# A change to a kernel

A Trainium2 kernel in raw Bass. Each change is traced through the code before it is run; then its result is given, and at the end why.

## The inputs

From the reference program:

~~~python
kernel_name = 'mk_metaformer_d1_conv_nchw256_r4_a9059a'
~~~

The reference program's inputs, by name, type and shape:

~~~text
x: float32 [32, 64, 16, 16]
L0_conv_weight: float32 [64, 1, 3, 3]
L0_conv_bias: float32 [64]
L0_conv_scl_in: float32 [64]
L0_conv_srarh_shift: float32 [64]
L0_conv_pad_fill = 0.0
L0_ffn_W_gat: float32 [64, 16]
L0_ffn_att_src: float32 [4, 4]
L0_ffn_att_dst: float32 [4, 4]
L0_ffn_b_gat: float32 [16]
L0_ffn_ln_gamma: float32 [16]
L0_ffn_ln_beta: float32 [16]
L0_ffn_W1: float32 [4, 64, 128]
L0_ffn_b1: float32 [4, 128]
L0_ffn_W2: float32 [4, 128, 64]
L0_ffn_b2: float32 [4, 64]
L0_ffn_edge_index: int32 [2, 262144]
~~~

## The kernel

This version passes the check below. Parts that the changes do not touch are left out, as marked.

~~~python
import concourse.bass as bass
from concourse import mybir
from contextlib import ExitStack
F32 = mybir.dt.float32
BF16 = mybir.dt.bfloat16
I32 = mybir.dt.int32
I16 = mybir.dt.int16
ALU = mybir.AluOpType
ACT = mybir.ActivationFunctionType
AX = mybir.AxisListType
P = 128
B, C, S = 32, 64, 256
SIDE = 16
NODES = B * S
# ... lines 15 to 36 left out
GT = 32
NG = 17
NT = 520
ROWS = 88
NM = NT // 8
NTB = ROWS * XB
NPAIR = -(-NM // 2)
RUNS = GT // 8
HT = HEADS * GT
# ... lines 46 to 55 left out
RING, BREATH = 3, 8
# ... lines 57 to 105 left out
def last_tile(r):
    return min((r + 1) * BANK // STEP + DRIFT // STEP - 1, NT - 1)
# ... lines 108 to 110 left out
    it = m // RUNS - 2
    return it if m % RUNS >= 2 else it - 1
def build(nc, A, out):
    ctx = ExitStack()
    with ctx:
# ... lines 116 to 122 left out
        dst_d = dram("dst_d", [NG * GT * P], I16)
# ... lines 124 to 203 left out
        rhs = sb("rhs", [P, GT, SPLITS, PART], BF16)
# ... lines 205 to 209 left out
        gathered = [sb(f"gath{n}", [P, GT, ROW]) for n in range(RING)]
        head_rows = sb("head_rows", [P, HEADS, GT])
        scans = sb("scans", [HT, 5, P])
        adsb = [sb(f"adsb{n}", [P, CH], BF16) for n in range(RUNS)]
        vals = sb("vals", [P, GT, PART])
        rest = sb("rest", [P, GT, PART])
        relbase = vals[:, :, :].rearrange("p t n -> p (t n)")[:, 0:NTB].bitcast(I32)
        low16 = scans[0:ROWS, :, :].rearrange("p a n -> p (a n)")[:, 0:WIDE // 2].bitcast(I16)
        high16 = gathered[RING - 1][0:ROWS, :, :].rearrange("p t n -> p (t n)")[:, 0:WIDE // 2].bitcast(I16)
        accsb = [sb(f"accsb{n}", [SPLITS * PART, CH]) for n in range(2)]
        gsum = sb("gsum", [P, TB2, PART])
        hist_sb = sb("hist_sb", [LH, LW + 1])
        hist_row = sb("hist_row", [LH, LW])
        zero16 = sb("zero16", [QUAD, CH], BF16)
        rowblk = sb("rowblk", [P, NM])
        ident16 = sb("ident16", [P, P], BF16)
        b2s = sb("b2s", [GROWS, SPLITS, 2, C], BF16)
        cnt = sb("cnt", [P, 2, BLOCKS])
        brow = sb("brow", [P, ROW])
        flags = sb("flags", [P, 9])
        junk = sb("junk", [P, 3, 16])
        bad_f = sb("bad_f", [P, 2])
        bad_i = sb("bad_i", [1, 1], I32)
        ident = sb("ident", [P, P])
        blockmean = sb("blockmean", [P, P])
        centring = sb("centring", [P, P])
        ones = sb("ones", [P, P])
        halves = sb("halves", [P, 2])
        onesrow = ones[0:1, :]
        iota_i = rest[:, :, :].rearrange("p t n -> p (t n)")[:, 0:T2W].bitcast(I32)
        iota16 = sb("iota16", [P, T2W], I16)
        iotaf = sb("iotaf", [P, 2 * P])
        part_i = sb("part_i", [P, 8], I32)
        part_f = sb("part_f", [P, 7])
        pick = sb("pick", [P, P + GT - 5], BF16)
        fold = sb("fold", [P, PART])
        turn_mask = sb("turn_mask", [GROWS, JN])
        node_i = sb("node_i", [P, BLOCKS], I32)
        node_f = sb("node_f", [P, BLOCKS])
        w3 = sb("w3", [P, 9])
        chan = sb("chan", [P, 3])
        half_s = sb("half_s", [P, 4])
        pow_i = sb("pow_i", [P, 2], I32)
        pad_i = sb("pad_i", [P, 2], I32)
        pad_t = sb("pad_t", [P, 6], I32)
        pad_f = sb("pad_f", [P, 2])
        signs_i = sb("signs_i", [P, 8], I32)
        signs = sb("signs", [P, LOG_ROWS])
        flips = sb("flips", [P, LOG_ROWS])
        wgat = sb("wgat", [P, 2, HE])
        w1 = sb("w1", [P, 2, EXP, P])
        b1 = sb("b1", [P, EXP])
        w2 = sb("w2", [P, EXP, C])
        b2 = sb("b2", [GROWS, 2, C])
        rowc = sb("rowc", [P, 5, HE])
        cst = sb("cst", [P, 8])
        eps = cst[:, 0:3]
        c_half, c_magic, c_unmagic, c_low = (cst[:, n:n + 1] for n in range(3, 7))
        grow = sb("grow", [P, ROW])
        gst = sb("gst", [P, GST])
        gnew = sb("gnew", [P, GST])
        gcol = sb("gcol", [P, 2], I32)
        gdst = sb("gdst", [P, 1])
        AT8 = 0
        SORTED = 0
        ROWS_AT = [keys[0]] + [keys[1]] * (LOG_ROWS - 1)
        OTHER = 1 - SORTED
        cols_x = [keys[n][:, W9:W9 + WIDE] for n in range(2)]
        COLS_AT = [cols_x[n % 2] for n in range(LOG_ROWS)]
        spare = [keys[0][:, WIDE:W9], keys[1][:, WIDE:W9], keys[0][:, W9 + WIDE:COLS]]
        kd = keys[OTHER][0:HEADS * GT, 0:NG * P // 2].bitcast(I16).rearrange("p (g i) -> p g i", i=P)
        dst16 = keys[OTHER][0:ROWS, NG * P // 2:NG * P // 2 + WIDE // 2].bitcast(I16)
        dst32 = keys[SORTED][0:ROWS, W9:W9 + WIDE].bitcast(I32)
        ab = [keys[n][:, 0:BLOCKS * PART].rearrange("p (x n) -> p x n", n=PART) for n in range(2)]
        tr_in = ctx.enter_context(nc.psum_tensor("tr_in", [P, 1024], F32))
        tr_out = ctx.enter_context(nc.psum_tensor("tr_out", [P, 1024], F32))
        psum = [None] * 4 + [ctx.enter_context(nc.psum_tensor(f"ps{n}", [P, 512], F32)) for n in range(4, 8)]
        ps_centre, ps_var, ps_conv = psum[4:7]
        ps_h = ps_var
        acc = [[bank[0:SPLITS * PART, a * CH:(a + 1) * CH] for a in range(2)] for bank in (tr_in, tr_out)]
        ps_ad, ps_row, ps_gate, ps_ex = psum[4:8]
        hist_ps = ps_ex
        last_banks = (ps_row, ps_ad, ps_gate)
        spread_i = keys[0][0:GROWS, BLOCKS * PART:COLS].bitcast(BF16).rearrange("p (k m) -> p k m", k=KH)
        names = ("edges_in x_in conv_in chan_in pad_in gat_in rows_in w1_in b1_in w2_in b2_in consts pool made taps_made dve act "
                 "signs_ready shifts_ready keys_out cols_out cols_in rows_back blocks_sorted sorted_ready ranked "
                 "ln1_centred ln1_squared ln1_var ln1_std ln1_scale spread_ready padded_ready conv_done acc_out wrapped scaled "
                 "wrap_ready floor_ready shift_ready x1_ready ln2_centred ln2_squared ln2_ready h_done h_used vtok_std "
# ... lines 298 to 304 stand in the diff
        s = {n: sem(n) for n in names}
        block = ctx.enter_context(nc.Block())
        @block.sync
        def _(sp):
            for n in range(2):
                sp.dma_start(keys[n][:, :].bitcast(I32), A["edge_index"][n].rearrange("(p t) -> p t", p=P)) \
                  .then_inc(s["edges_in"], 16)
            xv = A["x"].rearrange("(c h b) k i j -> h b k c (i j)", h=2, b=2)
            for h in range(2):
                for n in range(2):
                    sp.dma_start(x_sb[h * C:(h + 1) * C, :].rearrange("p (c b s) -> p b c s", b=2, s=S)[:, n], xv[h][n]) \
                      .then_inc(s["x_in"], 16)
            for h in range(2):
                rows = slice(h * C, (h + 1) * C)
                sp.dma_start(w3[rows, :], A["weight"].rearrange("c a i j -> c (a i j)")).then_inc(s["conv_in"], 16)
                for n, name in enumerate(("bias", "scl_in", "srarh_shift")):
                    sp.dma_start(chan[rows, n:n + 1], A[name].rearrange("(c a) -> c a", a=1)).then_inc(s["chan_in"], 16)
            sp.dma_start(pad_i[:, :], A["pad"].bitcast(I32).rearrange("(a n) -> a n", a=1).broadcast_to([P, 2])) \
              .then_inc(s["pad_in"], 16)
            sp.wait_ge(s["consts"], 1)
            for h in range(2):
                rows = slice(h * C, (h + 1) * C)
                sp.dma_start(wgat[rows, h, :], A["W_gat"]).then_inc(s["gat_in"], 16)
                sp.dma_start(w1[rows, h, :, :], A["W1"].rearrange("e c n -> c e n")).then_inc(s["w1_in"], 16)
            for n, name in enumerate(("att_src", "att_dst")):
                sp.dma_start(rowc[:, n, :], A[name].rearrange("(a h) e -> a (h e)", a=1).broadcast_to([P, HE])) \
                  .then_inc(s["rows_in"], 16)
            for n, name in enumerate(("b_gat", "ln_gamma", "ln_beta")):
                sp.dma_start(rowc[:, 2 + n, :], A[name].rearrange("(a n) -> a n", a=1).broadcast_to([P, HE])) \
                  .then_inc(s["rows_in"], 16)
            with nc.allow_non_contiguous_dma(reason="small weights"):
                sp.dma_start(b1[:, :], A["b1"].rearrange("e n -> n e")).then_inc(s["b1_in"], 16)
            sp.dma_start(w2[:, :, :], A["W2"].rearrange("e n c -> n e c")).then_inc(s["w2_in"], 16)
            for n in range(SPLITS * 2 * JN):
                sp.dma_start(b2[n * EXP:(n + 1) * EXP, n // JN % 2, :], A["b2"]).then_inc(s["b2_in"], 16)
            state_rows = state_d.rearrange("(p t) r -> p (t r)", p=P)
            sp.wait_ge(s["state_zero"], 1)
            sp.dma_start(state_rows, zero_rows).then_inc(s["state_clear"], 16)
            sp.wait_ge(s["table_ready"], 1)
            sp.dma_start(rows_d.rearrange("(p t) r -> p (t r)", p=P), table[:, :, :].rearrange("p t r -> p (t r)")) \
              .then_inc(s["rows_out"], 16)
            sp.wait_ge(s["rows_out"], 16)
            sp.dma_start(brow[:, :], rows_d[NODES - 1:NODES, :].broadcast_to([P, ROW])).then_inc(s["brow_in"], 16)
            sp.wait_ge(s["low_ready"], 1)
            for copy, values in ((low_d, low16), (high_d, high16)):
                sp.dma_start(copy.rearrange("(p t) -> p t", p=ROWS), values).then_inc(s["low_out"], 16)
            sp.wait_ge(s["dst_ready"], 1)
            sp.dma_start(dst_d[0:NTB * P].rearrange("(p t) -> p t", p=ROWS), dst16).then_inc(s["dst_out"], 16)
            left = NG * GT * P - NTB * P
            for n in range(0, left, CH):
                sp.dma_start(dst_d[NTB * P + n:NTB * P + n + CH].rearrange("(a t) -> a t", a=1), dst16[ROWS - 1:ROWS, 0:CH]) \
                  .then_inc(s["dst_out"], 16)
            sp.wait_ge(s["dst_out"], 16 * (1 + left // CH))
            sp.wait_ge(s["low_out"], 32)
            tiles = dst_d.rearrange("(g t i) -> t g i", t=GT, i=P)
            for h in range(HEADS):
                sp.dma_start(kd[h * GT:(h + 1) * GT, :, :], tiles).then_inc(s["kd_in"], 16)
            pairs = low_d.rearrange("(j n) -> j n", n=2 * RUN)
            halves_d = high_d.rearrange("(j r h n) -> j h r n", r=2, h=2, n=BANK)
            def spread_pair(j):
                if j >= 2:
                    sp.wait_ge(s["bc_used"], j - 1)
                sp.dma_start(bcast[j % 2], pairs[j:j + 1, :].broadcast_to([P, 2 * RUN])).then_inc(s[f"bc_in{j % 2}"], 16)
                for h in range(2):
                    sp.dma_start(kblock[j % 2][h * HALF:(h + 1) * HALF, :, :],
                                 halves_d[j, h:h + 1, :, :].broadcast_to([HALF, 2, BANK])).then_inc(s[f"kb_in{j % 2}"], 16)
            sp.wait_ge(s["hist_used"], APIECES)
            for j in range(2):
                spread_pair(j)
            sp.wait_ge(s["state_clear"], 16)
            sp.wait_ge(s["bad_ready"], 1)
            bad = sp.value_load(bad_i[0:1, 0:1], min_val=0, max_val=1)
            with sp.If(bad == 1):
                for n in range(2):
                    sp.dma_start(keys[n][:, :].bitcast(I32), A["edge_index"][n].rearrange("(p t) -> p t", p=P)) \
                      .then_inc(s["g_in"], 16)
                sp.wait_ge(s["g_init"], 1)
                sp.dma_start(state_rows, G[:, :, :].rearrange("p t r -> p (t r)")).then_inc(s["g_out"], 16)
                sp.wait_ge(s["g_scat"], 16 * COLS)
            with sp.Else():
# ... lines 385 to 392 left out
            def general_sums(k):
                if k >= 1:
                    sp.wait_ge(s["gsum_used"], k)
                first, n = NODE_SPANS[k]
                sp.dma_start(gsum[:, 0:n, :], state_d.rearrange("(p t) r -> p t r", p=P)[:, first:first + n, 0:PART]) \
                  .then_inc(s["gsum_in"], 16)
# ... lines 399 to 401 left out
            for g in range(NG):
                for j in range(2 * g + 4, min(2 * g + 6, NPAIR)):
                    spread_pair(j)
                if g - 1 in NODES_AT:
                    general_sums(NODES_AT.index(g - 1) + 1)
                for slot in range(SLOTS):
                    for c, k in gates_in(g - 1, slot - 1) if slot else gates_in(g - 2, SLOTS - 1):
                        if k == KH - 1:
                            store(c)
            for c, k in gates_in(NG - 1, SLOTS - 1):
                if k == KH - 1:
                    store(c)
            store(NCH - 1)
            sp.wait_ge(s["out_done"], 16 * 2 * NCH)
        @block.gpsimd
        def _(pool):
            steps = [0]
            def settle(ins):
                steps[0] += 1
                ins.then_inc(s["pool"], 1)
                pool.wait_ge(s["pool"], steps[0])
            settle(pool.memset(wgat[:, :, :], 0.0))
            settle(pool.memset(w1[:, :, :, :], 0.0))
            settle(pool.iota(signs_i[:, 7:8], [[0, 1]], base=0, channel_multiplier=1))
            settle(pool.iota(node_i[:, :], [[P, BLOCKS]], base=0, channel_multiplier=1))
            settle(pool.iota(relbase, [[STEP, NTB]], base=0, channel_multiplier=0))
            settle(pool.memset(b2[:, :, :], 0.0))
            settle(pool.iota(part_i[:, 0:1], [[0, 1]], base=0, channel_multiplier=1))
            pool.iota(iota_i, [[1, T2W]], base=0, channel_multiplier=0).then_inc(s["consts"], 1)
            pool.wait_ge(s["consts"], 1)
            for tile in (ident, blockmean):
                settle(pool.memset(tile[:, :], 0.0))
            settle(pool.memset(ones[:, :], 1.0))
            settle(pool.memset(halves[:, :], 0.0))
            settle(pool.memset(halves[0:C, 0:1], 1.0 / C))
            settle(pool.memset(halves[C:P, 1:2], 1.0 / C))
            settle(pool.memset(blockmean[0:C, 0:C], 1.0 / C))
            settle(pool.memset(blockmean[C:P, C:P], 1.0 / C))
            settle(pool.affine_select(out=ident[:, :], in_=ident[:, :], compare_op=ALU.not_equal, fill=1.0, base=0,
                                      pattern=[[-1, P]], channel_multiplier=1))
            pool.tensor_tensor(centring[:, :], ident[:, :], blockmean[:, :], ALU.subtract).then_inc(s["made"], 1)
            pool.wait_ge(s["conv_in"], 32)
            pool.wait_ge(s["made"], 1)
            for k in range(9):
                pool.tensor_scalar(taps[:, k, :], ident[:, :], w3[:, k:k + 1], None, ALU.mult).then_inc(s["taps_made"], 1)
                pool.wait_ge(s["taps_made"], k + 1)
            pool.memset(zero_rows, 0.0).then_inc(s["state_zero"], 1)
            def wrap(c):
                a, b = qa[c % 4], qb[c % 4]
                pool.wait_ge(s["wrapped"], c + 1)
                settle(pool.tensor_tensor(b, a, b, ALU.subtract))
                settle(pool.tensor_scalar(qt, b, 0.0, None, ALU.is_lt))
                pool.tensor_tensor(a, b, qt, ALU.add).then_inc(s["wrap_ready"], 1)
                pool.wait_ge(s["wrap_ready"], c + 1)
            def floor_scaled(c):
                a, b = qa[c % 4], qb[c % 4]
                pool.wait_ge(s["scaled"], c + 1)
                settle(pool.tensor_tensor(qt, a, b, ALU.subtract))
                settle(pool.tensor_scalar(qt, qt, 0.0, None, ALU.is_lt))
                settle(pool.tensor_tensor(b, b, qt, ALU.subtract))
                pool.tensor_scalar(b, b, 32768.0, None, ALU.min).then_inc(s["floor_ready"], 1)
                pool.wait_ge(s["floor_ready"], c + 1)
            def floor_shifted(c):
                a, b = qa[c % 4], qb[c % 4]
                cs = slice(c * CH, (c + 1) * CH)
                pool.wait_ge(s["shift_ready"], c + 1)
                settle(pool.tensor_tensor(qt, a, b, ALU.subtract))
                settle(pool.tensor_scalar(qt, qt, 0.0, None, ALU.is_lt))
                settle(pool.tensor_tensor(b, b, qt, ALU.subtract))
                settle(pool.tensor_scalar(b, b, 255.0, -32.0, ALU.min, ALU.add))
                pool.tensor_tensor(x_sb[:, cs], x_sb[:, cs], b, ALU.add).then_inc(s["x1_ready"], 1)
                pool.wait_ge(s["x1_ready"], c + 1)
            for c in range(0, NCH, 2):
                for step in (wrap, floor_scaled, floor_shifted):
                    step(c)
                    step(c + 1)
            node_bound = pool.to_reg(NODES - 1)
            def gather_rows(g):
                v = g % RING
                if g >= RING:
# ... lines 482 to 491 stand in the diff
                gather_rows(g)
            pool.wait_ge(s["bad_ready"], 1)
            bad = pool.value_load(bad_i[0:1, 0:1], min_val=0, max_val=1)
            with pool.If(bad == 1):
                pool.wait_ge(s["g_idx"], 1)
                pool.wait_ge(s["g_out"], 16)
                with pool.Fori(0, COLS) as i:
                    pool.tensor_copy(gcol[:, 0:1], keys[0][:, bass.ds(i, 1)].bitcast(I32))
                    pool.tensor_copy(gcol[:, 1:2], keys[1][:, bass.ds(i, 1)].bitcast(I32))
                    pool.tensor_copy(gdst[:, :], g_dstf[:, bass.ds(i, 1)]).then_inc(s["g_col"], 1)
                    pool.wait_ge(s["g_col"], i + 1)
                    pool.sem_inc(s["g_begun"], 1)
                    pool.indirect_dma_start(out=grow[:, :], out_offset=None, in_=rows_d,
                                            in_offset=bass.IndirectOffsetOnAxis(ap=gcol[:, 0:1], axis=0),
                                            bounds_check=node_bound, oob_is_err=False).then_inc(s["g_row"], 16)
                    pool.indirect_dma_start(out=gst[:, :], out_offset=None, in_=state_d,
                                            in_offset=bass.IndirectOffsetOnAxis(ap=gcol[:, 1:2], axis=0),
                                            bounds_check=node_bound, oob_is_err=False).then_inc(s["g_state"], 16)
                    pool.wait_ge(s["g_new"], i + 1)
                    pool.sem_inc(s["g_begun"], 1)
                    pool.indirect_dma_start(out=state_d, in_=gnew[:, :], in_offset=None,
                                            out_offset=bass.IndirectOffsetOnAxis(ap=gcol[:, 1:2], axis=0),
                                            bounds_check=node_bound, oob_is_err=False).then_inc(s["g_scat"], 16)
                    pool.wait_ge(s["g_scat"], i * 16 + 16)
            with pool.Else():
                pass
            for g in range(RING - 1, NG):
                gather_rows(g)
        @block.tensor
        def _(pe):
            T = nc.tensor
            pe.wait_ge(s["made"], 1)
            pe.wait_ge(s["x_in"], 64)
            def variance(c):
                pe.wait_ge(s["ln1_squared"], c + 1)
                for j in range(JN):
                    last = T.matmul(ps_var[:, 8 * c + 2 * j:8 * c + 2 * j + 2], square[c % 2][:, j * P:(j + 1) * P], halves[:, :],
                                    start=True, stop=True)
                last.then_inc(s["ln1_var"], 1)
            for c in range(NCH):
                bank = (ps_centre, ps_conv)[c % 2]
                if c >= 2:
                    pe.wait_ge(s["ln1_squared"], c - 1)
                T.matmul(bank[:, :], centring[:, :], x_sb[:, c * CH:(c + 1) * CH], start=True, stop=True) \
                    .then_inc(s["ln1_centred"], 1)
                if c >= 1:
                    variance(c - 1)
            variance(NCH - 1)
            pe.wait_ge(s["taps_made"], 9)
            pe.wait_ge(s["gat_in"], 32)
            wg = wgat[:, :, :].rearrange("p a n -> p (a n)")
            def spread(bank, scales):
                for j in range(JN):
                    for h in range(2):
                        last = T.matmul(bank[h * C:(h + 1) * C, j * P:(j + 1) * P], scales(j, h).broadcast_to([P, C]),
                                        ident[:, :], start=True, stop=True)
                last.then_inc(s["spread_ready"], 1)
            def scales_for(c):
                pe.wait_ge(s["ln1_scale"], 1)
                if c >= 1:
                    pe.wait_ge(s["padded_ready"], c)
                if c >= 4:
                    pe.wait_ge(s["h_used"], min(c // 2 * 2 - 2, 4))
                spread(ps_var, lambda j, h: std1[:, 0, c * 8 + 2 * j + h:c * 8 + 2 * j + h + 1])
            def conv(c):
                pe.wait_ge(s["padded_ready"], c + 1)
                if c >= 1:
                    pe.wait_ge(s["acc_out"], c)
                for k in range(9):
                    last = T.matmul(ps_conv[:, :], taps[:, k, :],
                                    padded[c % 2][:, :, k // 3:k // 3 + SIDE, k % 3:k % 3 + SIDE],
                                    start=(k == 0), stop=(k == 8))
                last.then_inc(s["conv_done"], 1)
            def norm2(c):
                pe.wait_ge(s["x1_ready"], c + 1)
                T.matmul(ps_centre[:, :], centring[:, :], x_sb[:, c * CH:(c + 1) * CH], start=True, stop=True) \
                    .then_inc(s["ln2_centred"], 1)
                pe.wait_ge(s["ln2_squared"], c + 1)
                if c >= 1:
                    pe.wait_ge(s["h_used"], c)
# ... lines 572 to 665 left out
            def bias_rows(m):
                if m >= 1:
                    pe.wait_ge(s["adsb_ready"], m)
                if folds_before(m) >= 1:
                    pe.wait_ge(s["fl_used"], folds_before(m))
# ... lines 671 to 675 left out
            def bias_by_head(g):
# ... lines 677 to 679 left out
                for m in runs:
                    for u in range(4):
                        at = GT - 5 - m % RUNS * 8 - u
# ... lines 683 to 694 left out
            def clear_bank(r):
                if r >= 2:
                    pe.wait_ge(s["accsb_ready"], r - 1)
                for a in range(2):
                    T.matmul(acc[r % 2][a], zero16[:, 0:SPLITS * PART], zero16[:, :], start=True, stop=False)
            def accumulate(m):
                pe.wait_ge(s["sel_ready"], m + 1)
                pe.wait_ge(s["rhs_ready"], m // RUNS + 1)
                for u in range(8):
                    t = m * 8 + u
                    begin = STEP * t - DRIFT
                    for r, first, end in parts_of(t):
                        last = T.matmul(acc[r % 2][t % 2][:, first - r * BANK:end - r * BANK],
                                        rhs[:, t % GT, :, :].rearrange("p s n -> p (s n)"),
                                        sel[m % RUNS][:, u, first - begin:end - begin], start=False, stop=last_tile(r) - t < 2)
                last.then_inc(s["agg_done"], 1)
            def fold_splits(r):
                pe.wait_ge(s["accsb_ready"], r + 1)
                pe.wait_ge(s["adsb_ready"], min(RUNS * (r + 3) + 2, NM))
                if r >= 1:
                    pe.wait_ge(s["fl_used"], r)
# ... lines 716 to 719 left out
                last.then_inc(s["fl_done"], 1)
# ... lines 721 to 835 left out
        def _(act):
# ... lines 837 to 862 left out
                settle(N.activation(b, a, ACT.Identity, bias=c_magic))
                N.activation(b, b, ACT.Identity, bias=c_unmagic).then_inc(s["wrapped"], 1)
            def scale_out(c):
                a, b = qa[c % 4], qb[c % 4]
                act.wait_ge(s["wrap_ready"], c + 1)
                if c == 0:
                    act.wait_ge(s["shifts_ready"], 1)
                settle(N.activation(a, a, ACT.Identity, bias=c_low, scale=65536.0))
                settle(N.activation(a, a, ACT.Relu, scale=half_s[:, 1:2]))
                settle(N.activation(b, a, ACT.Identity, bias=c_magic))
                N.activation(b, b, ACT.Identity, bias=c_unmagic).then_inc(s["scaled"], 1)
            def shift_out(c):
                a, b = qa[c % 4], qb[c % 4]
                act.wait_ge(s["floor_ready"], c + 1)
                settle(N.activation(a, b, ACT.Identity, bias=half_s[:, 0:1], scale=pow_i[:, 1:2].bitcast(F32)))
                settle(N.activation(b, a, ACT.Identity, bias=c_magic))
                N.activation(b, b, ACT.Identity, bias=c_unmagic).then_inc(s["shift_ready"], 1)
            def centre2(c):
                act.wait_ge(s["ln2_centred"], c + 1)
                N.activation(ln2[:, c * CH:(c + 1) * CH], ps_centre[:, :], ACT.Copy)
                N.activation(square2, ps_centre[:, :], ACT.Square).then_inc(s["ln2_squared"], 1)
                act.wait_ge(s["h_done"], c + 1)
                hp = ps_h[:, 0:JN * (2 * HE + 2)].rearrange("p (j n) -> p j n", n=2 * HE + 2)
                ts = slice(TB * c, TB * (c + 1))
                N.activation(table[:, ts, 0:HE].rearrange("p (h j) n -> p j h n", h=2),
                             hp[:, :, 0:2 * HE].rearrange("p j (h n) -> p j h n", h=2), ACT.Copy)
                N.activation(vtok[:, 0, ts].rearrange("p (h j) -> p j h", h=2), hp[:, :, 2 * HE:2 * HE + 2], ACT.Copy) \
                 .then_inc(s["h_used"], 1)
            def thermometer(piece):
                if piece == 0:
                    act.wait_ge(s["lo_bias"], 1)
                n = piece * HP
                if piece < APIECES:
                    lo = lo_a[piece % AHEAD]
                    if piece >= AHEAD:
                        act.wait_ge(s["hist_used"], piece - AHEAD + 1)
                else:
                    lo = lo_b[(piece - APIECES) % BRING]
                    if piece >= APIECES + BRING:
                        act.wait_ge(s["hist_used"], piece - BRING + 1)
                for j in range(HP):
                    last = N.activation(lo[:, j, :], iotaf[:, 0:LW], ACT.Sign, bias=clam[:, n + j:n + j + 1], scale=-1.0)
                last.then_inc(s["lo_ready"], 1)
            def requantise(c):
                for step in (scale_out, shift_out):
                    step(c)
                    step(c + 1)
            conv_out(0)
            conv_out(1)
            requantise(0)
            for c in (2, 4):
                conv_out(c)
                conv_out(c + 1)
                centre2(c - 2)
                centre2(c - 1)
                requantise(c)
            def thermometers(*at):
                for step in at:
                    for piece in pieces_at(step):
                        thermometer(piece)
            conv_out(6)
            thermometers(1, 3, 4, 5)
            conv_out(7)
            requantise(6)
            centre2(4)
            centre2(5)
            thermometers(8)
            centre2(6)
            centre2(7)
            act.wait_ge(s["h_used"], NCH)
            N.activation(vtok[:, 1, :], vtok[:, 0, :], ACT.Sqrt, bias=eps[:, 1:2]).then_inc(s["vtok_std"], 1)
            thermometers(*range(9, 2 * LOG_ROWS + 1))
            act.wait_ge(s["bad_ready"], 1)
            bad = act.value_load(bad_i[0:1, 0:1], min_val=0, max_val=1)
            with act.If(bad == 1):
                with act.Fori(0, COLS) as i:
                    act.wait_ge(s["g_diff"], i + 1)
                    N.activation(w4[:, 0:2, 0, :], m5[:, 0:2, 1, :], ACT.Exp).then_inc(s["g_w"], 1)
            with act.Else():
                pass
# ... lines 943 to 949 stand in the diff
                 .then_inc(s["heads_ready"], 1)
            def keep_rows(g):
                act.wait_ge(s["row_done"], g + 1)
                N.activation(scans[:, 0, :], ps_row[:, P:2 * P], ACT.Copy).then_inc(s["row_ready"], 1)
            def weights(g):
                act.wait_ge(s["diff_ready"], g + 1)
                if g >= 1:
                    act.wait_ge(s["scan_back"], g)
                N.activation(scans[:, 4, :], scans[:, 2, :], ACT.Exp).then_inc(s["w_ready"], 1)
            def keep_weights(g):
                act.wait_ge(s["scan_back"], g + 1)
                if g >= 1:
                    act.wait_ge(s["rhs_ready"], g)
                N.activation(vals[:, :, HEADS:2 * HEADS], ps_row[:, 2 * P:3 * P].rearrange("p (h t) -> p t h", t=GT), ACT.Copy)
                N.activation(vals[:, :, 0:HEADS], ps_row[:, 3 * P:4 * P].rearrange("p (h t) -> p t h", t=GT), ACT.Copy) \
                 .then_inc(s["vals_in"], 1)
            def split_high(g):
                act.wait_ge(s["prod_ready"], g + 1)
                if g >= 1:
                    act.wait_ge(s["agg_done"], RUNS * g)
                N.activation(rhs[:, :, 0, :], vals[:, :, :], ACT.Copy).then_inc(s["high_ready"], 1)
            def split_mid(g):
                act.wait_ge(s["rest_ready"], g + 1)
                N.activation(rhs[:, :, 1, :], rest[:, :, :], ACT.Copy).then_inc(s["mid_ready"], 1)
            def keep_sums(r):
                act.wait_ge(s["agg_done"], last_tile(r) // 8 + 1)
                if r >= 1:
                    act.wait_ge(s["fl_done"], r)
                N.activation(accsb[0][:, :], acc[r % 2][0], ACT.Copy)
                N.activation(accsb[1][:, :], acc[r % 2][1], ACT.Copy).then_inc(s["accsb_ready"], 1)
            def gelu(c, k):
                n = c * KH + k
                act.wait_ge(s["hid_ps"], n + 1)
                if c >= 2:
                    act.wait_ge(s["out_ps"], c - 1)
                N.activation(hidden[c % 2][:, k, :], ps_ex[:, :], ACT.Gelu, bias=b1[:, k % EXP:k % EXP + 1]).then_inc(s["hid_ready"], 1)
            def node_functions(k):
                w4, nt, nsm = (node_tiles(NODE_SPANS[k][1])[n] for n in (1, 2, 5))
                act.wait_ge(s["node_diff"], k + 1)
                N.activation(w4[:, :, :, :], w4[:, :, :, :], ACT.Exp).then_inc(s["node_w"], 1)
                act.wait_ge(s["node_var"], k + 1)
                N.activation(nsm[1], nsm[0], ACT.Sqrt, bias=eps[:, 2:3], scale=1.0 / HE).then_inc(s["node_std"], 1)
                act.wait_ge(s["top_ready"], k + 1)
                N.activation(nt[5], nt[4], ACT.Exp).then_inc(s["top_exp"], 1)
            def fill(g, slot):
                for piece in pieces_in(g, slot):
                    thermometer(piece)
                for c, k in plain_hidden_in(g, slot):
                    gelu(c, k)
                for c, k in gates_in(g, slot):
                    gelu(c + 1, k)
            thermometers(2 * LOG_ROWS + 1)
            edge_heads(0)
            keep_rows(0)
            weights(0)
            for g in range(NG):
                keep_weights(g)
                split_high(g)
                if g + 1 < NG:
                    edge_heads(g + 1)
                split_mid(g)
                if g + 1 < NG:
                    keep_rows(g + 1)
                    weights(g + 1)
                fill(g, 0)
                if g >= 1:
                    keep_sums(g - 1)
                fill(g, 1)
                fill(g, 2)
                fill(g, 3)
                if g == HIST_GROUPS - 1:
                    act.wait_ge(s["hist_used"], NPIECE)
                    N.activation(hist_sb[:, 0:LW], hist_ps[0:LH, 0:LW], ACT.Copy, scale=0.5)
                    N.activation(hist_sb[:, LW:LW + 1], hist_ps[0:LH, 0:1], ACT.Copy, scale=-0.5).then_inc(s["hist_kept"], 1)
                if g in NODES_AT:
                    node_functions(NODES_AT.index(g))
            node_functions(len(NODE_SPANS) - 1)
        @block.vector
        def _(dve):
            V = nc.vector
# ... lines 1030 to 1085 left out
            def shapes():
# ... lines 1087 to 1106 left out
                V.tensor_scalar(part_f[:, 3:4], h, float(GT), float(GT - 5), ALU.mult, ALU.add)
# ... lines 1108 to 1112 left out
                V.tensor_scalar(pick[:, :], iotaf[:, 0:P + GT - 5], part_f[:, 3:4], None, ALU.is_equal)
# ... lines 1114 to 1234 left out
            dve.wait_ge(s["state_clear"], 16)
# ... lines 1236 to 1317 left out
            V.tensor_scalar(flags[0:1, 3:4], kt[0:1, NT:NT + 1], DROP, None, ALU.is_lt)
# ... lines 1319 to 1323 left out
            link(V.scalar_tensor_tensor(out=kt[:, 0:NT], in0=rel[:, 0:NT], scalar=float(T2W), in1=kt[:, 0:NT],
                                        op0=ALU.is_ge, op1=ALU.mult, accum_out=flags[:, 4:5]))
            link(V.tensor_scalar(kt[:, 0:NT], rel[:, 0:NT], 0.0, None, ALU.is_lt, ALU.add, accum_out=flags[:, 7:8]))
# ... lines 1327 to 1454 left out
            def products(g):
                rows = gathered[g % RING][:, :, :]
                dve.wait_ge(s["vals_in"], g + 1)
                w = vals[:, :, HEADS:2 * HEADS].rearrange("p t (h a) -> p t h a", a=1).broadcast_to([P, GT, HEADS, EXP])
# ... lines 1459 to 1462 left out
                dve.sem_inc(s["rows_used"], 1)
# ... lines 1464 to 1471 left out
            def keep_sums(r):
                dve.wait_ge(s["fl_done"], r + 1)
                b = r * BB
                V.tensor_copy(ab[b // (BLOCKS // 2)][:, 2 * b % BLOCKS:2 * b % BLOCKS + 2 * BB, :],
                              ps_ad[:, 0:2 * BB * PART].rearrange("p (a n) -> p a n", n=PART)).then_inc(s["fl_used"], 1)
# ... lines 1477 to 1485 left out
            def nodes(k):
# ... lines 1487 to 1491 left out
                dve.wait_ge(s["fl_used"], (first + TB2) // BB)
                dve.wait_ge(s["gsum_in"], 16 * (k + 1))
# ... lines 1494 to 1501 left out
                dve.sem_inc(s["gsum_used"], 1)
# ... lines 1503 to 1695 left out
~~~

## The check

Each version is built for the chip and then run in the instruction-level simulator with its race detector on. The run must end, and the outputs must be finite and agree with the reference within bounds. A version can fail by a data race, a semaphore race, a deadlock, NaN or inf, wrong values, a read of memory that it has not written, or a refusal by the build. The simulator fills memory that was never written with NaN and refuses most reads of bytes that still belong to an earlier tile. The race detector takes semaphore waits and drains, with what follows from them, as order. Queue order serves between TensorE's matmuls and transposes, except in the row-tile case below; on another engine it does not order a compute instruction's write after an earlier compute instruction's read, whatever the distance. It also counts as data races, when nothing orders them, two engines on one PSUM bank and 32-partition quadrant, reads included; two matmuls from different row tiles of one tiling mode into one bank and quadrant; and two Pool instructions in which different Q7 cores both read or both write the same 16 partitions, the cores being counted from each operand's start partition. A wait on an engine's compute instruction covers its earlier compute instructions. Most reads of SBUF or PSUM bytes last written under another tensor's name are refused, padding included.

## Change 1, to the kernel above

~~~diff
--- before.py
+++ after.py
@@ -298,7 +298,7 @@
                  "table_ready rows_out brow_in idx_ready dst_ready dst_out kd_in flags_ready bad_ps bad_ready "
                  "bc_in0 bc_in1 kb_in0 kb_in1 bc_used low_ready low_out oht_ready ad_done adsb_ready scanned row_done row_ready diff_ready w_ready "
                  "heads_ready scan_in scan_back vals_in prod_ready high_ready rest_ready mid_ready rhs_ready sel_ready agg_done "
-                 "accsb_ready fl_done fl_used gath0 gath1 gath2 rows_used state_zero state_clear gsum_in gsum_used "
+                 "accsb_ready fl_done fl_used even0 even1 even2 odd0 odd1 odd2 rows_used state_zero state_clear gsum_in gsum_used "
                  "lo_bias hi_ready lo_ready hist_used hist_kept hist_diff cnt_ps cnt_ready shapes "
                  "hid_ps hid_ready turn_ps turned gate_ps gated out_ps gates_ready node_diff node_w node_var node_std top_ready top_exp final out_done "
                  "g_in g_idx g_out g_begun g_init g_col g_row g_state g_spread g_dve g_diff g_w g_vals g_sum g_new g_scat").split()
@@ -482,10 +482,10 @@
                     pool.wait_ge(s["rows_used"], g - RING + 1)
                 for t in range(min(GT, NT - g * GT)):
                     if t and t % BREATH == 0:
-                        pool.wait_ge(s[f"gath{v}"], 16 * (g // RING * GT + t))
+                        pool.wait_ge(s[f"even{v}"], 8 * (g // RING * GT + t))
                     pool.indirect_dma_start(out=gathered[v][:, t, :], out_offset=None, in_=rows_d,
                                             in_offset=bass.IndirectOffsetOnAxis(ap=index[:, g * GT + t:g * GT + t + 1], axis=0),
-                                            bounds_check=node_bound, oob_is_err=False).then_inc(s[f"gath{v}"], 16)
+                                            bounds_check=node_bound, oob_is_err=False).then_inc(s[f"odd{v}" if t % 2 else f"even{v}"], 16)
             pool.wait_ge(s["rows_out"], 16)
             pool.wait_ge(s["idx_ready"], 1)
             for g in range(RING - 1):
@@ -943,7 +943,9 @@
             act.wait_ge(s["b1_in"], 16)
             act.wait_ge(s["ln2_ready"], NCH)
             def edge_heads(g):
-                act.wait_ge(s[f"gath{g % RING}"], 16 * (GT * (g // RING) + min(GT, NT - g * GT)))
+                landed = 8 * (GT * (g // RING) + min(GT, NT - g * GT))
+                act.wait_ge(s[f"even{g % RING}"], landed)
+                act.wait_ge(s[f"odd{g % RING}"], landed)
                 if g >= 1:
                     act.wait_ge(s["scan_in"], g)
                 N.activation(head_rows[:, :, :], gathered[g % RING][:, :, HE:ROW].rearrange("p t h -> p h t"), ACT.Copy) \
~~~

### Trace

1. Hunks in order.
 - Names: `gath0 gath1 gath2` leave the semaphore list; `even0..2` and `odd0..2` enter (net +3).
 - `gather_rows`: the BREATH wait moves to `even{v}` with factor 8 instead of 16; each gather increments `odd{v}` or `even{v}` by 16 according to `t % 2`.
 - `edge_heads`: one wait on `gath` becomes two waits, on even and odd, each at `landed`.
 - Buffers `gathered[0..2]`, `index` and `rows_d` keep their shapes and addresses.

2. Names. Is there room for three more semaphores? Counting the list line by line: 17+9+11+10+10+15+11+11+9+16+16 = 135 before, 138 after. The Trainium skill's overview gives 256 per NeuronCore. No existing name is `even*` or `odd*`. The SBUF tensors are named by `f"gath{n}"` in `sb(...)`, which is a separate naming and stays. A leftover `s["gath..."]` would be a key error; the printed lines hold none after the change. The left-out lines cannot be inspected, though they are marked as untouched.

3. Breath wait, first group, g=0, v=0: t=0..7 issues evens 0,2,4,6 and odds 1,3,5,7. At t=8 the wait is `8 * (0 + 8)` = 64. Four evens at 16 give 64, so the count is reachable and needs every even issued so far. At t=16: 128 against 8 evens. At t=24: 192 against 12 evens. No wait is above what has been issued, so no self-deadlock; none is below it, so no partial sum can be met by a mix of DMAs. That matters because the DMA page warns that two in-flight DMAs sharing one semaphore can fill an intermediate count.

4. Middle trip, g=7, v=1, g//RING=2: earlier groups 1 and 4 gave 16 evens each, so 32*16=512. At t=8 the wait is `8 * (64 + 8)` = 576 = 512+64. It closes. Last trip, g=16, v=1, g//RING=5: `min(32, 520-512)` = 8 trips, t=0..7, so no breath wait is executed.

5. Reader counts. `landed` for g=0 is 8*32=256; 16 evens and 16 odds each give 256. For g=7: 8*(64+32)=768, and three groups of 16 on each parity give 768. For g=16: 8*(160+8)=1344; five full groups give 1280 on each parity, plus 4*16=64. Equal on both. Every tile size is even (32 or 8), so the parity never splits unevenly.

6. Can increments of a later group reach ACT's wait early? Group g+3 shares v. Its gathers sit behind `pool.wait_ge(s["rows_used"], g - RING + 1)`, that is rows_used >= 1 for g=3. DVE raises that in `products(0)`, which first waits `vals_in` >= 1. ACT raises `vals_in` in `keep_weights(0)`, issued after both waits of `edge_heads(0)`. So no group-3 increment can precede ACT's odd or even wait for group 0. The same chain holds for g=13 to 16.

7. Does dropping Pool's wait on odd gathers expose data? Odd DMAs write `gathered[v][:, t, :]`, a distinct t for each DMA, and read `index` and `rows_d`, which they do not alter. Rewriting slot v needs old odd writes landed: ACT waited for all odds at `landed`, and the chain of step 6 carries that to Pool through rows_used. DVE's `products` reads `gathered` after `vals_in`, again behind both ACT waits. Ordering is complete without Pool watching odd.

8. The slot-2 alias `high16` lies in `gathered[RING - 1]`. Group 2 is issued by `range(RING - 1, NG)`, after `bad_ready` and the If block; that gate was never the gath semaphore. The lines that raise `bad_ready` are left out and unchanged, so this access is neither better nor worse ordered.

9. Queue depth. BREATH also bounds outstanding gathers. Odds now have no direct bound within a group: at t=24 the 12 odds issued in that group have no wait of Pool on their own semaphore. The debugging page names descriptor overflow on the Pool queue as a hang cause. Is it reached? The even waits pace the same issue stream: at t=24 all 12 evens have landed, and on each ring descriptors are consumed in order, so odds issued ahead of a completed even are already taken from the ring. Only the completion of the odd issued after the last even may lag, not ring occupancy. No hang follows from the printed lines.

10. Weighing. Counts match exactly at first, middle and last trips, and no dead wait or early wait was found. The riskiest new access is ACT's read of odd columns of `gathered`, unseen by Pool; `act.wait_ge(s[f"odd{g % RING}"], landed)` closes it. The residual risk is an unseen user of the old names or a model of in-flight DMA depth. The forecast is a pass.

Verdict before the run: it passes the check (chance of passing: 92 in 100).

### Result

The version passed the check.

## Why change 1 passed

A near version failed with a semaphore race:

~~~text
SemaphoreRace: Pool (I-598) waits for semaphore $186 gath0 >= 112, which can be met by Pool (I-589) (incremented it to 16), Pool (I-590) (incremented it to 32), Pool (I-591) (incremented it to 48), Pool (I-592) (incremented it to 64), Pool (I-593) (incremented it to 80), Pool (I-594) (incremented it to 96), Pool (I-595) (incremented it to 112) and also by Pool (I-590) (incremented it to 32), Pool (I-591) (incremented it to 48), Pool (I-592) (incremented it to 64), Pool (I-593) (incremented it to 80), Pool (I-594) (incremented it to 96), Pool (I-595) (incremented it to 112), Pool (I-596) (incremented it to 128): on hardware the wait may pass after either.
~~~

From that version to this one:

~~~diff
--- before.py
+++ after.py
@@ -299,5 +299,5 @@
                  "bc_in0 bc_in1 kb_in0 kb_in1 bc_used low_ready low_out oht_ready ad_done adsb_ready scanned row_done row_ready diff_ready w_ready "
                  "heads_ready scan_in scan_back vals_in prod_ready high_ready rest_ready mid_ready rhs_ready sel_ready agg_done "
-                 "accsb_ready fl_done fl_used gath0 gath1 gath2 rows_used state_zero state_clear gsum_in gsum_used "
+                 "accsb_ready fl_done fl_used even0 even1 even2 odd0 odd1 odd2 rows_used state_zero state_clear gsum_in gsum_used "
                  "lo_bias hi_ready lo_ready hist_used hist_kept hist_diff cnt_ps cnt_ready shapes "
                  "hid_ps hid_ready turn_ps turned gate_ps gated out_ps gates_ready node_diff node_w node_var node_std top_ready top_exp final out_done "
@@ -483,8 +483,8 @@
                 for t in range(min(GT, NT - g * GT)):
                     if t and t % BREATH == 0:
-                        pool.wait_ge(s[f"gath{v}"], 16 * (g // RING * GT + t - 1))
+                        pool.wait_ge(s[f"even{v}"], 8 * (g // RING * GT + t))
                     pool.indirect_dma_start(out=gathered[v][:, t, :], out_offset=None, in_=rows_d,
                                             in_offset=bass.IndirectOffsetOnAxis(ap=index[:, g * GT + t:g * GT + t + 1], axis=0),
-                                            bounds_check=node_bound, oob_is_err=False).then_inc(s[f"gath{v}"], 16)
+                                            bounds_check=node_bound, oob_is_err=False).then_inc(s[f"odd{v}" if t % 2 else f"even{v}"], 16)
             pool.wait_ge(s["rows_out"], 16)
             pool.wait_ge(s["idx_ready"], 1)
@@ -944,5 +944,7 @@
             act.wait_ge(s["ln2_ready"], NCH)
             def edge_heads(g):
-                act.wait_ge(s[f"gath{g % RING}"], 16 * (GT * (g // RING) + min(GT, NT - g * GT)))
+                landed = 8 * (GT * (g // RING) + min(GT, NT - g * GT))
+                act.wait_ge(s[f"even{g % RING}"], landed)
+                act.wait_ge(s[f"odd{g % RING}"], landed)
                 if g >= 1:
                     act.wait_ge(s["scan_in"], g)
~~~

The place most likely to break is Pool's BREATH wait inside a group, because several gathers count on one semaphore while in flight. The near version shows it: with `16 * (g // RING * GT + t - 1)` at g=0, t=8 Pool waits for `gath0 >= 112` after eight gathers. Seven increments reach 112, and the message lists two sets: I-589 to I-595, or I-590 to I-596. The DMA page gives the same hazard: completions are not FIFO, and a later DMA's engine increments can fill the count.

Here evens alone count on `even{v}`, and `8 * (g // RING * GT + t)` asks for all issued so far: 64 from four evens at t=8, 128 from eight at t=16, 192 from twelve at t=24. No subset can meet it. The odds have no intermediate wait; ACT waits for both at `landed`, 256 each for g=0.

Before a slot is refilled, `pool.wait_ge(s["rows_used"], g - RING + 1)` follows `products`, which waits on `vals_in`, raised by ACT after both waits. So no group-3 increment can reach group 0's waits, and odd writes are ordered before the refill. The deciding rule, that among gathers in flight with no order between them only the full issued count identifies its increments, comes from the message and the DMA page.

The trace in hindsight. The forecast was right. Step 3 decided it: the wait is neither above nor below what was issued; steps 5 to 7 close the reader and the refill.

Step 2's sum holds: the printed lines hold 17, 9, 11, 10, 10, 15, 11, 11, 9, 16 and 16 names, 135 before and 138 after. That is still below the 256 on the core, of which some are reserved.

Step 9's "already taken from the ring" agrees with the DMA page for odds issued ahead of a completed even, since on this path all 16 engines post the increment and descriptors of one queue start in order; the odd issued after the last even, t=23 at t=24, is not covered, so "not ring occupancy" is too wide. The simulator pass settles nothing about Pool ring occupancy on a chip; not run. Step 8 rests on left-out lines for `bad_ready`.

To carry over. When one stream of in-flight DMAs is split over two semaphores, check that every intermediate wait equals the full count issued on its own semaphore, unless the increments it leaves out are ordered after those it counts or after the wait itself, and that what the consumer waits on covers the DMAs of both before the buffer is refilled; here ACT waits on both.
